# A change to a kernel

A Trainium2 kernel in raw Bass for eight cores. Each change is traced through the code before it is run; then its result is given, and at the end why.

## The inputs

From the reference program:

~~~python
kernel_name = 'mk_sandwich_d1_jaxref_1024_cb2dc1'
def setup_inputs(seed: int = 0):
    np.random.seed(seed)
    _w = jnp.asarray
    def _L0_attn_setup():
        import jax, jax.numpy as jnp
        import numpy as np
        import math
        H = 16
        HD = 64
        def get_slopes(n):
            def pow2(n):
                start = 2 ** (-2 ** (-(math.log2(n) - 3)))
                return [start * start ** i for i in range(n)]
            if math.log2(n).is_integer():
                return pow2(n)
            c = 2 ** math.floor(math.log2(n))
            return pow2(c) + get_slopes(2 * c)[0::2][:n - c]
        key = jax.random.key(seed)
        ks = jax.random.split(key, 6)
        b, n, d = (2, 2048, 1024)
        s = 1.0 / math.sqrt(d)
        return {'x': jax.random.normal(ks[0], (b, n, d), jnp.float32), 'Wq': jax.random.normal(ks[1], (d, d), jnp.float32) * s, 'Wk': jax.random.normal(ks[2], (d, d), jnp.float32) * s, 'Wv': jax.random.normal(ks[3], (d, d), jnp.float32) * s, 'Wo': jax.random.normal(ks[4], (d, d), jnp.float32) * s, 'bo': jnp.zeros((d,), jnp.float32)}
    _L0_attn_in = _L0_attn_setup()
    def _L0_ffn_setup():
        import jax, jax.numpy as jnp
        import numpy as np
        MANT_BITS = 8
        _PWL_X = jnp.linspace(-4.0, 4.0, 33, dtype=jnp.float32)
        _PWL_Y = 0.5 * _PWL_X * (1.0 + jax.lax.erf(_PWL_X / jnp.sqrt(jnp.float32(2.0))))
        def float2fix(x, mantissa_bits):
            s = jnp.float32(2.0 ** mantissa_bits)
            q = jnp.round(x * s) / s
            return x + jax.lax.stop_gradient(q - x)
        def pwlin_gelu_basic(x, mantissa_bits_in, mantissa_bits_out):
            xq = float2fix(x, mantissa_bits_in)
            y = jnp.interp(xq, _PWL_X, _PWL_Y)
            y = jnp.where(xq > 4.0, xq, jnp.where(xq < -4.0, jnp.float32(0.0), y))
            return float2fix(y, mantissa_bits_out)
        key = jax.random.key(seed)
        k_x, k_w1, k_b1, k_w2, k_b2 = jax.random.split(key, 5)
        dim, ff_dim = (1024, 4096)
        B, S = (32, 512)
        sc1 = 1.0 / np.sqrt(dim)
        sc2 = 1.0 / np.sqrt(ff_dim)
        return {'x': jax.random.normal(k_x, (B, S, dim), dtype=jnp.float32), 'w1': jax.random.uniform(k_w1, (dim, ff_dim), jnp.float32, -sc1, sc1), 'b1': jax.random.uniform(k_b1, (ff_dim,), jnp.float32, -sc1, sc1), 'w2': jax.random.uniform(k_w2, (ff_dim, dim), jnp.float32, -sc2, sc2), 'b2': jax.random.uniform(k_b2, (dim,), jnp.float32, -sc2, sc2)}
    _L0_ffn_in = _L0_ffn_setup()
    _d = {
        "L0_attn_x": _L0_attn_in["x"],
        "L0_attn_Wq": _L0_attn_in["Wq"],
        "L0_attn_Wk": _L0_attn_in["Wk"],
        "L0_attn_Wv": _L0_attn_in["Wv"],
        "L0_attn_Wo": _L0_attn_in["Wo"],
        "L0_attn_bo": _L0_attn_in["bo"],
        "L0_ffn_w1": _L0_ffn_in["w1"],
        "L0_ffn_b1": _L0_ffn_in["b1"],
        "L0_ffn_w2": _L0_ffn_in["w2"],
        "L0_ffn_b2": _L0_ffn_in["b2"],
    }
    _x0 = _d["L0_attn_x"]
    _d["L0_attn_x"] = jax.random.normal(jax.random.fold_in(jax.random.key(seed), 1), (4, 4096, 1024), dtype=_x0.dtype)
    del _x0
    return _d
~~~

## The kernel

This version passes the check below. Parts that the changes do not touch are left out, as marked.

~~~python
import contextlib
import itertools
import numpy as np
import ml_dtypes
import concourse.bass as bass
import concourse.mybir as mybir
from concourse.bass_utils import run_bass_kernel_spmd
F32 = mybir.dt.float32
BF16 = mybir.dt.bfloat16
I32 = mybir.dt.int32
AF = mybir.ActivationFunctionType
ALU = mybir.AluOpType
B, N, D = 4, 4096, 1024
H = 16
FF = 4096
NP = 16
MYN = NP * 128
NG = 4
HP = H // 2
SLOPES = [2.0 ** (-0.5 * (i + 1)) for i in range(H)]
MSHIFT = 12.0
RMAGIC = 12582912.0
SB0 = 16512
def build_nc():
    nc = bass.Bass("TRN2", target_bir_lowering=False)
    ap = lambda nm, shp, ty, kind: nc.dram_tensor(nm, shp, ty, kind=kind).ap()
    x_d = ap("x_full", [N, D], F32, "ExternalInput")
    wqkv_d = ap("wqkv", [3, HP, 128, 1024], F32, "ExternalInput")
    wo_d = ap("wo", [128, 8 * 1024], F32, "ExternalInput")
    w1_d = ap("w1", [32 * 128, 1024], F32, "ExternalInput")
    w2_d = ap("w2", [FF, D], F32, "ExternalInput")
    b1_d = ap("b1", [128, 32], F32, "ExternalInput")
    bo_d = ap("bo", [1, D], F32, "ExternalInput")
    b2_d = ap("b2", [1, D], F32, "ExternalInput")
    ident_d = ap("identc", [128, 128], BF16, "ExternalInput")
    mask_d = ap("maskc", [128, 256], BF16, "ExternalInput")
    bias_d = ap("biasc", [128, H * 16], F32, "ExternalInput")
    vfac_d = ap("vfacc", [128, H * 8], F32, "ExternalInput")
    zcol_d = ap("zcolc", [128, H * 16], BF16, "ExternalInput")
    sel_d = ap("selc", [128, 3], F32, "ExternalInput")
    out_d = ap("out", [MYN, D], F32, "ExternalOutput")
    x2_d = ap("x2scr", [MYN, D], F32, "Internal")
    w1b_d = ap("w1bf", [32 * 128, 1024], BF16, "Internal")
    ENG = ("sync", "tensor", "vector", "scalar", "gpsimd")
    ops = {e: [] for e in ENG}
    seen = {e: {} for e in ENG}
    own = {"tensor": "t", "vector": "v", "scalar": "s", "gpsimd": "g"}
    cnt = {s: 0 for s in own.values()}
    semh = {}
    def put(eng, fn, after=(), inc=False):
        need = {}
        for tok in after:
            if tok is not None and tok[1] > max(seen[eng].get(tok[0], 0), need.get(tok[0], 0)):
                need[tok[0]] = tok[1]
        seen[eng].update(need)
        todo = list(need.items())
        for s, v in todo[:-1]:
            ops[eng].append(lambda io, s=s, v=v: io.wait_ge(semh[s], v))
        last = todo[-1] if todo else None
        tok = None
        if inc:
            cnt[own[eng]] += 1
            tok = (own[eng], cnt[own[eng]])
        def run(io, last=last, fn=fn, tok=tok):
            i = fn(io)
            if last:
                i.wait_op(semh[last[0]], last[1], "sem-ge")
            if tok:
                i.then_inc(semh[tok[0]], 1)
        ops[eng].append(run)
        return tok
    def dma(eng, out, in_, sem, after=()):
        need = {}
        for tok in after:
            if tok is not None and tok[1] > max(seen[eng].get(tok[0], 0), need.get(tok[0], 0)):
                need[tok[0]] = tok[1]
        seen[eng].update(need)
        for s, v in need.items():
            ops[eng].append(lambda io, s=s, v=v: io.wait_ge(semh[s], v))
        cnt[sem] = cnt.get(sem, 0) + 16
        ops[eng].append(lambda io: io.dma_start(out=out, in_=in_).then_inc(semh[sem], 16))
        return (sem, cnt[sem])
    addr = {"at": SB0}
    def sb(nm, cols, ty, at=None):
        size = cols * (2 if ty == BF16 else 4)
        if at is None:
            at = addr["at"]
            addr["at"] = (at + size + 31) // 32 * 32
        return nc.alloc_sbuf_tensor_at(nm, [128, cols], ty, offset=at)
    ident = sb("ident", 128, BF16)
    mask = sb("mask", 256, BF16)
    biasT = sb("biasT", H * 16, F32)
    vfac = sb("vfac", H * 8, F32)
    zcol = sb("zcol", H * 16, BF16)
    sel = sb("sel", 3, F32)
    b1s = sb("b1s", 32, F32)
    borow = sb("borow", D, BF16)
    b2row = sb("b2row", D, BF16)
    b2all = sb("b2all", D, F32, addr["at"] - 4 * D)
    ones = sb("ones", 128, BF16)
    nhalf = sb("nhalf", 1, F32)
    q25 = sb("q25", 1, F32)
    NS = 4
    bst = [sb(f"bst{i}", 12, F32) for i in range(NS)]
    mv = [sb(f"mv{i}", 2, F32) for i in range(NS)]
    rs = [sb(f"rs{i}", 3, F32) for i in range(NS)]
    nm = [sb(f"nm{i}", 1, F32) for i in range(NS)]
    nmx = sb("nmx", NP, F32)
    zt = [sb(f"zt{i}", 4, F32) for i in range(2)]
    rz = [sb(f"rz{i}", 4, F32) for i in range(2)]
    X0 = addr["at"]
    R0 = X0 + 8 * 1024
    R1 = R0 + 32 * 1024
    R2 = R1 + 64 * 1024
    R3 = R2 + 16 * 1024
    K = 1024
    ctx = sb("ctx", NP * D, BF16, R0)
    xlT = sb("xlT", 8 * N, BF16, R1)
    K2 = [[sb(f"K2_{b}{h}", MYN, BF16, R3 + (b * 2 + h) * 4 * K) for h in range(2)] for b in range(2)]
    Q2 = [[sb(f"Q2_{b}{h}", MYN, BF16, R3 + (16 + (b * 2 + h) * 4) * K) for h in range(2)] for b in range(2)]
    VB = 32 * 2 * 66
    Vb = [sb(f"V{b}", VB, BF16, R3 + 32 * K + b * VB * 2) for b in range(2)]
    r = R3 + 32 * K + 2 * VB * 2
    Wb = [[sb(f"W{b}{k}", 1024, BF16, r + (b * 3 + k) * 2 * K) for k in range(3)] for b in range(2)]
    kst = [sb(f"kst{i}", 512, BF16, r + (12 + i) * K) for i in range(4)]
    P = [sb(f"P{i}", 1024, BF16, r + (16 + 2 * i) * K if i < 6 else X0 + 2 * (i - 6) * K) for i in range(8)]
    end_b = r + 28 * K
    NX = 8
    xst = [sb(f"xst{i}", D, F32, R0 + i * 4 * K) for i in range(NX)]
    xl = [sb(f"xl{i}", D, BF16, r + (16 + 2 * i) * K) for i in range(4)]
    bt = [sb(f"bt{i}", D, F32, R2 + i * 4 * K) for i in range(3)]
    bh = [sb(f"bh{i}", D, BF16, R2 + (12 + 2 * i) * K) for i in range(2)]
    w2s = sb("w2s", 32 * 1024, BF16, R1)
    wos = sb("wos", 8 * 1024, BF16, R2)
    xl2T = [sb(f"xl2T{g}", 8 * 512, BF16, X0 if g == 0 else R3 + (g - 1) * 8 * K) for g in range(NG)]
    ctxT = [sb(f"ctxT{i}", 1024, BF16, R3 + (70 + 2 * i) * K) for i in range(2)]
    ctxTe = [sb(f"ctxTe{i}", 1024, BF16, r + 2 * i * K) for i in range(2)]
    sume = [sb(f"sume{i}", D, F32, r + (4 + 4 * i) * K) for i in range(2)]
    xl2 = [sb(f"xl2_{i}", D, BF16, R3 + (74 + 2 * i) * K) for i in range(2)]
    x2 = [sb(f"x2_{i}", D, F32, R1 + (48 + 4 * i) * K) for i in range(4)]
    hq = sb("hq", 40 * 512, BF16, X0)
    x2in = [sb(f"x2in{i}", D, F32, R2 + 4 * i * K) for i in range(2)]
    osb = [sb(f"osb{i}", D, F32, R2 + (8 + 4 * i) * K) for i in range(2)]
    ot = [sb(f"ot{i}", D, F32, R3 + (70 + 4 * i) * K) for i in range(2)]
    w1s = [sb(f"w1s{i}", 1024, BF16, R3 + (62 + 2 * i) * K) for i in range(4)]
    slots = [R3 + (24 + i * 2) * K for i in range(19)]
    chain = lambda nm_, n, ty: [sb(f"{nm_}{i}", 512, ty, slots.pop(0)) for i in range(n)]
    cu, cs, cr = chain("cu", 2, I32), chain("cs", 3, I32), chain("cr", 4, I32)
    g0, g1, cy = chain("g0_", 4, F32), chain("g1_", 4, F32), chain("cy", 2, I32)
    assert max(end_b, R3 + 78 * K) <= 229368, max(end_b, R3 + 78 * K)
    stk = contextlib.ExitStack()
    e = stk.enter_context
    with stk:
        ps = lambda s, nm_, cols, ty: s.enter_context(nc.psum_tensor(nm_, [128, cols], ty))
        st_a = contextlib.ExitStack()
        pj_a = [ps(st_a, f"pja{i}", 512, F32) for i in range(3)]
        pT = [ps(st_a, f"pT{i}", 1024, BF16) for i in range(4)]
        st_a.close()
        st_b = contextlib.ExitStack()
        pj_b = ps(st_b, "pjb", 512, F32)
        acc = ps(st_b, "acc", 512, F32)
        S = [ps(st_b, f"S{i}", 1024, F32) for i in range(3)]
        st_b.close()
        st_e = contextlib.ExitStack()
        pjT = ps(st_e, "pjT", 1024, BF16)
        st_e.close()
        st_c = contextlib.ExitStack()
        pW = [ps(st_c, f"pW{i}", 1024, F32) for i in range(2)]
        pF = [ps(st_c, f"pF{i}", 512, F32) for i in range(2)]
        st_u = contextlib.ExitStack()
        pU = [ps(st_u, f"pU{i}", 1024, BF16) for i in range(2)]
        st_u.close()
        pF += [ps(st_c, f"pF{i}", 512, F32) for i in range(2, 4)]
        st_c.close()
        pO = pW
        t_load = {0: dma("sync", xst[0][:], x_d[0:128, :], "x0")}
        t_id = dma("sync", ident[:], ident_d, "id")
        for t in range(1, NX - 1):
            t_load[t] = dma("sync", xst[t][:], x_d[t * 128:(t + 1) * 128, :], f"x{t}")
        t_c = None
        for dst, src in ((vfac, vfac_d), (zcol, zcol_d), (mask, mask_d), (biasT, bias_d)):
            t_c = dma("sync", dst[:], src, "cl")
        def load_w(hp, after=()):
            t = None
            for k in range(3):
                t = dma("gpsimd", Wb[hp % 2][k][:], wqkv_d[k, hp], f"w{hp % 2}", after)
            return t
        t_w = {}
        put("vector", lambda io: io.memset(nhalf[:], -0.5))
        put("vector", lambda io: io.memset(q25[:], 0.25))
        put("vector", lambda io: io.memset(borow[:], 0.0))
        put("vector", lambda io: io.memset(b2row[:], 0.0))
        t_vset = put("vector", lambda io: io.memset(ones[:], 1.0), inc=True)
        sn = {"i": 0}
        slot_free = [[] for _ in range(NS)]
        def stats(halves, after):
            k = sn["i"] % NS
            sn["i"] += 1
            a = list(after) + slot_free[k]
            put("vector", lambda io: io.bn_stats(out=bst[k][:, 0:6], in_=halves[0]), after=a)
            t = put("vector", lambda io: io.bn_stats(out=bst[k][:, 6:12], in_=halves[1]), inc=True)
            return k, t
        def stats2(k, t, neg=False, eps=1e-5):
# ... lines 204 to 222 left out
        def ln_load(t):
            return dma("sync", xst[t % NX][:], x_d[t * 128:(t + 1) * 128, :], f"x{t % NX}",
                       [xfree[t % NX]])
        def ln_a(t, t_x):
            k, tk = stats((xst[t % NX][:, 0:512], xst[t % NX][:, 512:1024]), [t_x])
            return k, stats2(k, tk)
# ... lines 229 to 254 left out
        def proj_units(hp):
# ... lines 256 to 258 left out
            def kq(kind, blk):
# ... lines 260 to 268 left out
                for c in range(8):
# ... lines 270 to 273 left out
                    if c % 2 == 1 and c < 7:
                        yield 1
                if pjs["ev"] == "scalar":
                    t = put("scalar", lambda io: io.copy(out=kst[s][:], in_=pj[b][:]),
# ... lines 278 to 289 left out
                kq_t[hp, kind, blk] = t2
                yield 0
            def v(o, blk):
                b = pjn["i"] % len(pjs["banks"])
# ... lines 294 to 296 left out
                for i in range(4):
# ... lines 298 to 305 left out
                    if i < 3:
                        yield 1
                dst = zv[:, o, blk * 8:blk * 8 + 8, 0:64]
                f8 = (hp * 2 + o) * 8
                def evict(t=t):
                    pjfree[b] = v_t[hp, o, blk] = put("vector", lambda io: io.tensor_tensor(
                        out=dst, in0=pj[b][:].rearrange("p (t c) -> p t c", t=8),
                        in1=vfac[:, f8:f8 + 8].unsqueeze(2).broadcast_to([128, 8, 64]), op=ALU.mult),
                        after=[t, t_c, gate()], inc=True)
                if pjs["ev"] == "scalar":
                    evict_later.append(evict)
                else:
                    evict()
                yield 0
            def zfill():
                t = None
                for o in range(2):
                    z8 = (hp * 2 + o) * 16
                    t = put("gpsimd", lambda io, o=o, z8=z8: io.tensor_copy(
                        out=zv[:, o, :, 64:66].rearrange("p (g t) c -> p g t c", g=NG),
                        in_=zcol[:, z8:z8 + 16].rearrange("p (t c) -> p t c", c=2).unsqueeze(1)
                        .broadcast_to([128, NG, 8, 2])), after=[t_c, gate()], inc=True)
                v_t[hp, "z"] = t
                yield 0
            us = []
            for blk in range(NG):
# ... lines 332 to 386 left out
                    after=[p_t[i], t_c], inc=True)
        def av(i):
            hp, hh, g, js = steps[i]
            pb, h = hp % 2, hp * 2 + hh
            p = i % 8
            zv = Vb[pb][:].rearrange("p (o t x c) -> p o t x c", o=2, t=NP, x=2)
            first = True
            t = None
            todo = [(j, o, q) for j in js for o in range(2) for q in range(max(0, j - 4 * g), 4)]
            for j, o, q in todo:
                lastmm = (j, o, q) == todo[-1]
                at = o * 512 + put_at(g, j) + (q - max(0, j - 4 * g)) * 128
                t = put("tensor", lambda io, o=o, q=q, j=j, at=at, st=(j == 0 and first),
                        sp=(j == 4 * g + 3 and lastmm):
                        io.matmul(acc[:, q * 66:(q + 1) * 66], P[p][:, at:at + 128],
                                  zv[:, o, j, hh, :], start=st, stop=sp, skip_group_check=True),
                        after=[p_t[i], accfree[0], v_t[hp, 0, j // 4], v_t[hp, 1, j // 4], v_t[hp, "z"]]
                        if first else (), inc=lastmm)
                first = False
            Pfree[p] = t
            att_end[hp] = t
            if js[-1] < 4 * g + 3:
                return
            k = zn["i"] % 2
            zn["i"] += 1
            A3 = acc[:, 0:264].rearrange("p (q c) -> p q c", c=66)
            tz = put("vector", lambda io: io.tensor_copy(
                out=zt[k][:], in_=A3[:, :, 64]), after=[t], inc=True)
            tz = put("vector", lambda io: io.tensor_tensor(
                out=zt[k][:], in0=zt[k][:], in1=A3[:, :, 65], op=ALU.add), after=[tz], inc=True)
            tz = put("vector", lambda io: io.reciprocal(out=rz[k][:], in_=zt[k][:]), after=[tz], inc=True)
            c3 = ctx[:].rearrange("p (t c) -> p t c", t=NP)
            accfree[0] = put("vector", lambda io: io.tensor_tensor(
                out=c3[:, 4 * g:4 * g + 4, h * 64:(h + 1) * 64], in0=A3[:, :, 0:64],
                in1=rz[k][:].unsqueeze(2).broadcast_to([128, 4, 64]), op=ALU.mult),
                after=[tz], inc=True)
            ctx_t[hp, hh, g] = accfree[0]
        units = {hp: proj_units(hp) for hp in range(HP)}
        gen, pend = None, None
        def pieces(n, blocks):
            nonlocal gen
            for _ in range(n):
                if gen is None:
                    can = [hp for hp in (0, 1) if hp in t_w and units[hp] and units[hp][0][0] < blocks]
                    if not can:
                        return
                    gen = units[can[0]].pop(0)[2]
                if next(gen) != 1:
                    gen = None
        for t in range(32):
            k, t_r = ln_a(t, t_load[t])
            while evict_later:
                evict_later.pop(0)()
            if pend:
                ln_b(*pend)
            if t + NX - 1 < 32:
                t_load[t + NX - 1] = ln_load(t + NX - 1)
            if t in (2, 10):
                t_w[t // 10] = load_w(t // 10)
            pend = (t, k, t_r)
            if t > 8:
                pieces(4, (t - 1) // 8)
        ln_b(*pend)
        if gen:
            for _ in gen:
                pass
        for f in evict_later:
            f()
        t_ev0, t_ev1 = ("s", cnt["s"]), ("v", cnt["v"])
        t_bl = None
        for dst, src in ((sel, sel_d), (b1s, b1_d)):
            t_bl = dma("sync", dst[:], src, "bl")
        for i in range(3):
            t_bl = dma("sync", bt[0][i:i + 1, :], bo_d, "bl")
            t_bl = dma("sync", bt[1][i:i + 1, :], b2_d, "bl")
        p3 = slice(0, 3)
        bias_ops = [lambda io: io.tensor_scalar(
            out=b1s[:], in0=b1s[:], scalar1=256.0, scalar2=None, op0=ALU.mult),
            lambda io: io.tensor_scalar(
                out=bt[1][p3, :], in0=bt[1][p3, :], scalar1=256.0, scalar2=None, op0=ALU.mult)]
        for a, d in ((bt[0], borow), (bt[1], b2row)):
            bias_ops += [
                lambda io, a=a: io.tensor_copy(out=bh[0][p3, :], in_=a[p3, :]),
                lambda io, a=a: io.tensor_tensor(
                    out=a[p3, :], in0=a[p3, :], in1=bh[0][p3, :], op=ALU.subtract),
                lambda io, a=a: io.tensor_copy(out=bh[1][p3, :], in_=a[p3, :]),
                lambda io, a=a: io.tensor_tensor(
                    out=bt[2][p3, :], in0=a[p3, :], in1=bh[1][p3, :], op=ALU.subtract),
                lambda io: io.tensor_scalar(
                    out=bt[2][p3, :], in0=bt[2][p3, :], scalar1=sel[p3, 2:3], scalar2=None, op0=ALU.mult),
                lambda io: io.scalar_tensor_tensor(
                    out=bt[2][p3, :], in0=bh[1][p3, :], scalar=sel[p3, 1:2], in1=bt[2][p3, :],
                    op0=ALU.mult, op1=ALU.add),
                lambda io, d=d: io.scalar_tensor_tensor(
                    out=d[p3, :], in0=bh[0][p3, :], scalar=sel[p3, 0:1], in1=bt[2][p3, :],
                    op0=ALU.mult, op1=ALU.add)]
        t_b1 = t_bl
        C = {}
        t_x2s = {}
        x2free = [None] * 4
        EARLY = 2
        def c_load(j):
            C[j, "x"] = dma("sync", x2[j % 4][:], x_d[2 * j * 128:(2 * j + 1) * 128, :], f"xi{j % 4}",
                            x2free[j % 4])
        def c_sta(j):
            k, tk = stats((C[j, "sum"][:, 0:512], C[j, "sum"][:, 512:1024]), [C[j, "a"]])
            C[j, "k"] = k
            C[j, "r"] = stats2(k, tk)
            t = put("gpsimd", lambda io: io.tensor_scalar(
                out=rs[k][:, 2:3], in0=mv[k][:, 0:1], scalar1=-1.0, scalar2=None, op0=ALU.mult), inc=True)
            C[j, "nm"] = put("gpsimd", lambda io: io.tensor_tensor(
                out=nmx[:, j:j + 1], in0=rs[k][:, 2:3], in1=rs[k][:, 0:1], op=ALU.mult), after=[t], inc=True)
        def c_x2(j):
            b, k = j % 4, C[j, "k"]
            t = None
            for hf in range(2):
                sl = slice(hf * 512, (hf + 1) * 512)
                t = put("vector", lambda io, sl=sl: io.scalar_tensor_tensor(
                    out=x2[b][:, sl], in0=C[j, "sum"][:, sl], scalar=rs[k][:, 0:1], in1=x2[b][:, sl],
                    op0=ALU.mult, op1=ALU.add), after=[C[j, "x"], C[j, "r"]], inc=True)
            C[j, "read"] = t
            slot_free[k] = [t, C[j, "nm"]]
            t_x2s[j] = dma("sync", x2_d[j * 128:(j + 1) * 128, :], x2[b][:], f"xs{b}", [t])
            k2, tk = stats((x2[b][:, 0:512], x2[b][:, 512:1024]), [t])
            C[j, "k2"] = k2
            C[j, "r2"] = stats2(k2, tk, neg=True)
        def c_early(j):
            t = None
            for c in range(8):
                t = put("tensor", lambda io, c=c: io.transpose(
                    pjT[:, c * 128:(c + 1) * 128], ctx[:, j * D + c * 128:j * D + (c + 1) * 128], ident[:]),
                    after=[ctx_t[HP - 1, 1, 0], pjs["free"][0]] if c == 0 else (), inc=(c == 7))
            C[j, "left"] = t
            yield
            t = put("vector", lambda io: io.tensor_copy(out=ctxTe[j][:], in_=pjT[:]),
                    after=[t, proj_end], inc=True)
            pjs["free"][0] = C[j, "ct"] = t
            yield
            for hf in range(2):
                sl = slice(hf * 512, (hf + 1) * 512)
                for c in range(8):
                    put("tensor", lambda io, c=c, hf=hf: io.matmul(
                        pj_b[:], ctxTe[j][:, c * 128:(c + 1) * 128],
                        wos[:, c * 1024 + hf * 512:c * 1024 + (hf + 1) * 512],
                        start=(c == 0), stop=False),
                        after=[C[j, "ct"], pjs["free"][0], t_wo] if c == 0 else ())
                    if c == 3:
                        yield
                t = put("tensor", lambda io, sl=sl: io.matmul(
                    pj_b[:], ones[:], borow[:, sl], start=False, stop=True), after=[t_brow], inc=True)
                yield
                pjs["free"][0] = C[j, "a"] = put("vector", lambda io, sl=sl: io.tensor_copy(
                    out=sume[j][:, sl], in_=pj_b[:]), after=[t, proj_end], inc=True)
                if hf == 1:
                    C[j, "sum"] = sume[j]
                    c_sta(j)
                yield
            c_x2(j)
        t_w1 = {}
        def cast_w1(ft, after):
            t_w1[ft] = dma("gpsimd", w1b_d[ft * 128:(ft + 1) * 128, :], w1_d[ft * 128:(ft + 1) * 128, :],
                           "w1c", after)
        Sfree = [t_ev0] * 3
        pjs["banks"], pjs["free"], pjs["ev"] = [pj_b], [t_ev1], "vector"
        accfree[0] = t_ev1
        per = len(steps) // HP
        cost = lambda i: 0.19 + 2 * (512 - low(steps[i][2], steps[i][3])) * 0.00083
        todo = [(hp, n, u) for hp in range(HP) for _, n, u in units[hp]]
        left_of = {hp: len(units[hp]) for hp in range(HP)}
        rest = sum(n for _, n, _ in todo)
        t_w2, first_tiles = None, None
        until = len(steps) - 38
        behind = 0
        time_left = sum(cost(i) for i in range(until))
        gen, quota = None, 0.0
        def load_w2(f, sem, after):
            return dma("gpsimd", w2s[:, f * 1024:(f + 4) * 1024].rearrange("p (f d) -> p f d", f=4),
                       w2_d[f * 128:(f + 4) * 128, :].rearrange("(f p) d -> p f d", p=128), sem, after)
        def next_piece(i):
            nonlocal gen
            if gen is None:
                if not todo or behind < (todo[0][0] - 1) * per:
                    return 0
                gen = todo.pop(0)
            if next(gen[2]) != 1:
                hp, gen = gen[0], None
                left_of[hp] -= 1
                if left_of[hp] == 0 and hp + 2 < HP:
                    t_w[hp + 2] = load_w(hp + 2, [("t", cnt["t"])])
                return 2
            return 1
        for i in range(0, len(steps), 2):
            hp = steps[i][0]
            if 1 <= hp <= 4 and (i - per) % 8 == 0 and (i - per) // 8 < 32:
                cast_w1((i - per) // 8, [qk_t[i - 1]])
            qk(i)
            expo(i)
            qk(i + 1)
            expo(i + 1)
            if i:
                masked(i - 2)
                masked(i - 1)
            if i >= 8 and bias_ops:
                t_b1 = put("vector", bias_ops.pop(0), after=[t_b1], inc=True)
                if not bias_ops:
                    t_brow = t_b1
                    t_wo = dma("gpsimd", wos[:], wo_d, "wo", [t_brow])
            if rest > 0:
                quota += rest * (cost(i) + cost(i + 1)) / max(time_left, 1.0)
                time_left -= cost(i) + cost(i + 1)
            while quota >= 0.5:
                more = next_piece(i)
                if more == 0:
                    quota = min(quota, 1.0)
                    break
                quota -= 1
                rest -= 1
                if more == 2:
                    break
            if first_tiles:
                next(first_tiles, None)
            same = steps[behind][:3]
            while behind <= i - 3 and steps[behind][:3] == same:
                av(behind)
                behind += 1
            if rest == 0 and t_w2 is None:
                proj_end = ("t", cnt["t"])
                first_tiles = itertools.chain(*(c_early(j) for j in range(EARLY)))
                x2free = [[proj_end]] * 4
                for j in range(4):
                    c_load(j)
                for f in range(0, 24, 4):
                    t_w2 = load_w2(f, "w2", [proj_end])
        masked(len(steps) - 2)
        masked(len(steps) - 1)
        for i in range(behind, len(steps)):
            av(i)
        for _ in first_tiles:
            pass
        t_att = att_end[HP - 1]
        t_ctx = ("v", cnt["v"])
        ctx3 = ctx[:].rearrange("p (t c) -> p t c", t=NP)
        xl2T3 = [b[:].rearrange("p (c n) -> p c n", c=8) for b in xl2T]
        pUfree = [t_ctx, t_ctx]
        un = {"i": 0}
        pWfree = [t_ctx] * 2
        ctxTfree, xl2free = [t_ctx, t_ctx], [t_ctx, t_ctx]
        t_x2T = {}
        def c_transpose(src, ready):
            u = un["i"] % 2
            un["i"] += 1
            tm = None
            for c in range(8):
                tm = put("tensor", lambda io, c=c: io.transpose(
                    pU[u][:, c * 128:(c + 1) * 128], src[:, c * 128:(c + 1) * 128], ident[:]),
                    after=list(ready) + [pUfree[u]] if c == 0 else (), inc=(c == 7))
            return u, tm
        def c0(j):
            u, tm = c_transpose(ctx3[:, j, :], [t_ctx])
            te = put("scalar", lambda io: io.copy(out=ctxT[j % 2][:], in_=pU[u][:]),
                     after=[tm, ctxTfree[j % 2]], inc=True)
            pUfree[u] = te
            C[j, "ct"] = te
            C[j, "left"] = tm
        def c_wo(j):
            b, w = j % 2, j % 2
            t = None
            for c in range(8):
                for hf in range(2):
                    put("tensor", lambda io, c=c, hf=hf: io.matmul(
                        pW[w][:, hf * 512:(hf + 1) * 512], ctxT[b][:, c * 128:(c + 1) * 128],
                        wos[:, c * 1024 + hf * 512:c * 1024 + (hf + 1) * 512],
                        start=(c == 0), stop=False),
                        after=[C[j, "ct"], pWfree[w], t_wo] if c == 0 and hf == 0 else ())
            for hf in range(2):
                t = put("tensor", lambda io, hf=hf: io.matmul(
                    pW[w][:, hf * 512:(hf + 1) * 512], ones[:], borow[:, hf * 512:(hf + 1) * 512],
                    start=False, stop=True), after=[t_brow], inc=True)
            ctxTfree[b] = t
            C[j, "a"], C[j, "sum"] = t, pW[w]
        def c_xl(j):
            b, k = j % 4, C[j, "k2"]
            t = put("scalar", lambda io: io.activation(
                out=xl2[j % 2][:], in_=x2[b][:], func=AF.Identity, bias=nm[k][:], scale=rs[k][:, 0:1]),
                after=[C[j, "r2"], xl2free[j % 2]], inc=True)
            slot_free[k] = [t]
            C[j, "xl2"] = t
            x2free[b] = [t_x2s[j], t]
        def c_xt(j):
            b = j % 2
            u, tm = c_transpose(xl2[b], [C[j, "xl2"]])
            xl2free[b] = tm
            C[j, "xt"] = (u, tm)
        def c_xte(j):
            u, tm = C[j, "xt"]
            te = put("scalar", lambda io: io.copy(
                out=xl2T3[j // 4][:, :, (j % 4) * 128:(j % 4 + 1) * 128],
                in_=pU[u][:].rearrange("p (c n) -> p c n", c=8)), after=[tm], inc=True)
            pUfree[u] = te
            t_x2T[j] = te
        def c_parts(n):
            if EARLY <= n - 1 < NP:
                c_x2(n - 1)
                pWfree[(n - 1) % 2] = C[n - 1, "read"]
                yield
            if n + 1 < NP:
                c0(n + 1)
                yield
            if n < NP:
                c_wo(n)
                c_sta(n)
                yield
            if 0 <= n - 2 < NP:
                c_xl(n - 2)
                if n + 2 < NP:
                    c_load(n + 2)
                yield
            if 0 <= n - 3 < NP:
                c_xt(n - 3)
                yield
                c_xte(n - 3)
                yield
        w1free = [t_ctx] * 4
        pFfree = [t_ctx, t_ctx]
        pf = lambda n: n % 2 if n < 32 else n % 4
        t_hq = {}
        left = {}
        w1n = {"i": 0}
        t_w1l = {}
        order = [(g, ft) for g in range(NG) for ft in range(32)]
        def w1_load(n):
            s = n % 4
            ft = order[n][1]
            t_w1l[n] = dma("sync", w1s[s][:], w1b_d[ft * 128:(ft + 1) * 128, :], f"w1{s}",
                           [w1free[s], t_w1[31]])
        for n in range(4):
            w1_load(n)
        c0(EARLY)
        for n in range(EARLY, 7):
            for _ in c_parts(n):
                pass
        parts = itertools.chain(*(c_parts(n) for n in range(7, NP + 3)))
        n_parts = sum((0 <= n - 1 < NP) + (n + 1 < NP) + (n < NP) + (0 <= n - 2 < NP) + 2 for n in range(7, NP + 3))
        for done in range(1, 4):
            next(parts)
        places = hq[:].rearrange("p (s c) -> p s c", c=128)
        def place(g, ft):
            q, i = ft // 8, ft % 8
            c, h = i // 2, i % 2
            if g == 0:
                return 32 * (q + 1) + 4 * i, 1
            if g == 1:
                return (4 * i, 1) if q == 0 else (32 + 4 * i + q - 1, 32)
            if g == 2:
                if q == 0:
                    return 32 + 4 * i + 3, 32
                return (32 * q + 16 * h + c if c < 3 else 16 * h + q - 1), 4
            if q == 0:
                return (128 + 16 * h + c if c < 3 else 16 * h + 3), 4
            return (4 * (4 * h + q - 1) + c, 32) if c < 3 else (32 * q + 16 * h + 3, 4)
        def slots_of(g, ft):
            a, d = place(g, ft)
            return places[:, a:a + 3 * d + 1:d, :]
        def slot_of(g, ft, tl):
            a, d = place(g, ft)
            return places[:, a + tl * d, :]
        F = {}
        def f_mm(n):
            g, ft = order[n]
            b = pf(n)
            t = None
            for c in range(8):
                t = put("tensor", lambda io, c=c: io.matmul(
                    pF[b][:], w1s[n % 4][:, c * 128:(c + 1) * 128], xl2T3[g][:, c, :],
                    start=(c == 0), stop=(c == 7)),
                    after=[t_w1l[n], pFfree[b], t_x2T[4 * g + 3]] if c == 0 else (), inc=(c == 7))
                if c % 4 == 3 and c < 7:
                    yield
            w1free[n % 4] = t
            if n + 4 < len(order):
                w1_load(n + 4)
            F[n, "mm"] = t
            if n == 31:
                left[1, 0] = [t]
        def f_u(n):
            ft, b, k = order[n][1], pf(n), n % 2
            F[n, "u"] = put("scalar", lambda io: io.activation(
                out=cu[k][:], in_=pF[b][:], func=AF.Identity, bias=b1s[:, ft:ft + 1], scale=256.0),
                after=[F[n, "mm"], F.get((n - 2, "r"), t_ctx)], inc=True)
            pFfree[b] = F[n, "u"]
        def f_split(n):
            u, k, kr = n % 2, n % 3, n % 4
            F[n, "s"] = put("vector", lambda io: io.tensor_scalar(
                out=cs[k][:], in0=cu[u][:], scalar1=-64, scalar2=None, op0=ALU.bitwise_and),
                after=[F[n, "u"], F.get((n - 3, "g"))], inc=True)
            F[n, "r"] = put("vector", lambda io: io.tensor_scalar(
                out=cr[kr][:], in0=cu[u][:], scalar1=63, scalar2=None, op0=ALU.bitwise_and), inc=True)
        def f_g(n):
            k, kg = n % 3, n % 4
            put("scalar", lambda io: io.activation(
                out=g0[kg][:], in_=cs[k][:], func=AF.Gelu, bias=0.0, scale=1.0 / 256),
                after=[F[n, "s"], F.get((n - 4, "y"))])
            F[n, "g"] = put("scalar", lambda io: io.activation(
                out=g1[kg][:], in_=cs[k][:], func=AF.Gelu, bias=q25[:], scale=1.0 / 256), inc=True)
        def f_d(n):
            k = n % 4
            F[n, "d"] = put("vector", lambda io: io.tensor_tensor(
                out=g1[k][:], in0=g1[k][:], in1=g0[k][:], op=ALU.subtract),
                after=[F[n, "g"]], inc=True)
        def f_m(n):
            k = n % 4
            F[n, "m"] = put("vector", lambda io: io.scalar_tensor_tensor(
                out=g1[k][:], in0=cr[k][:], scalar=4.0, in1=g1[k][:], op0=ALU.mult, op1=ALU.mult),
                after=[F[n, "r"], F[n, "d"]], inc=True)
        def f_y(n):
            k = n % 4
            F[n, "y"] = put("vector", lambda io: io.scalar_tensor_tensor(
                out=cy[n % 2][:], in0=g0[k][:], scalar=256.0, in1=g1[k][:], op0=ALU.mult, op1=ALU.add),
                after=[F[n, "m"], t_hq.get(n - 2)], inc=True)
        def f_hq(n):
            g, ft = order[n]
            a = [F[n, "y"]] + ([C[ft // 2, "left"]] if g == 0 else left[g, ft // 8])
            src = cy[n % 2][:].rearrange("p (t c) -> p t c", t=4)
            t_hq[n] = put("scalar", lambda io: io.copy(out=slots_of(g, ft), in_=src), after=a, inc=True)
        t_x2l, x2infree, osbfree, otfree, pOfree = ({} for _ in range(5))
        def x2_load(j):
            t_x2l[j] = dma("sync", x2in[j % 2][:], x2_d[j * 128:(j + 1) * 128, :], f"xr{j % 2}",
                           [x2infree[j % 2], t_x2s[j]])
        def o_mm(g, tl):
            j = 4 * g + tl
            b = j % 2
            t = None
            halves = [(0,), (1,)] if j == NP - 1 else [(0, 1)]
            for hfs, ft in itertools.product(halves, range(32)):
                for hf in hfs:
                    t = put("tensor", lambda io, ft=ft, hf=hf: io.matmul(
                        pO[b][:, hf * 512:(hf + 1) * 512], slot_of(g, ft, tl),
                        w2s[:, ft * 1024 + hf * 512:ft * 1024 + (hf + 1) * 512],
                        start=False, stop=(ft == 31), skip_group_check=True),
# ... lines 826 to 828 left out
                if ft % 2 == 1:
                    yield
            if tl < 3:
                left[g + 1, tl + 1] = [t]
            else:
                left[g + 2, 0] = [t]
            F[j, "o"] = t
            yield
        def o_stat(j, hf, t):
            k = F[j, "ok"] = sn["i"] % NS
            sn["i"] += hf
            return put("vector", lambda io: io.bn_stats(
                out=bst[k][:, 6 * hf:6 * hf + 6], in_=osb[j % 2][:, hf * 512:(hf + 1) * 512]),
                after=slot_free[k] + [t], inc=True)
        def o_bias(j):
            pOfree[j % 2] = put("scalar", lambda io: io.copy(out=pO[j % 2][:], in_=b2all[:]),
                                after=[F[j - 2, "oa"] if j > 1 else pWfree[j]], inc=True)
        def o_a(j):
            b = j % 2
            t = None
            for hf in range(2):
                sl = slice(hf * 512, (hf + 1) * 512)
                t = put("vector", lambda io, sl=sl: io.tensor_scalar(
                    out=osb[b][:, sl], in0=pO[b][:, sl], scalar1=RMAGIC, scalar2=RMAGIC,
                    op0=ALU.add, op1=ALU.subtract), after=[F[j, "o", hf], osbfree[b]], inc=True)
                if j == NP - 1:
# ... lines 855 to 858 left out
        def o_b(j):
            b = j % 2
            if j == NP - 1:
                k, tk = F[j, "ok"], F[j, "oa"]
            else:
                k, tk = stats((osb[b][:, 0:512], osb[b][:, 512:1024]), [F[j, "oa"]])
            F[j, "ok"] = k
            t = stats2(k, tk, neg=True, eps=1e-5 * 65536.0)
            F[j, "or"] = put("gpsimd", lambda io: io.tensor_tensor(
                out=nm[k][:], in0=nm[k][:], in1=nmx[:, j:j + 1], op=ALU.add), after=[t], inc=True)
        def o_x(j):
            b, k = j % 2, F[j, "ok"]
            for hf in range(2) if j == NP - 1 else (0,):
                sl = slice(hf * 512, (hf + 1) * 512) if j == NP - 1 else slice(0, D)
                F[j, "ox", hf] = put("scalar", lambda io, sl=sl: io.activation(
                    out=ot[b][:, sl], in_=x2in[b][:, sl], func=AF.Identity, bias=nm[k][:], scale=1.0),
                    after=[F[j, "or"], t_x2l[j], otfree[b]], inc=True)
            x2infree[b] = F[j, "ox", hf]
            if j + 2 < NP:
                x2_load(j + 2)
        def o_c(j):
            b, k = j % 2, F[j, "ok"]
            for hf in range(2) if j == NP - 1 else (0,):
                sl = slice(hf * 512, (hf + 1) * 512) if j == NP - 1 else slice(0, D)
                t = put("vector", lambda io, sl=sl: io.scalar_tensor_tensor(
                    out=ot[b][:, sl], in0=osb[b][:, sl], scalar=rs[k][:, 0:1], in1=ot[b][:, sl],
                    op0=ALU.mult, op1=ALU.add), after=[F[j, "ox", hf], F[j, "or"]], inc=True)
                otfree[b] = dma("sync", out_d[j * 128:(j + 1) * 128, sl], ot[b][:, sl], f"o{b}", [t])
            osbfree[b] = t
            slot_free[k] = [t]
        late = []
        def tick():
            if late:
                late.pop(0)()
# ... lines 893 to 907 left out
        def ff1(n):
            for _ in f_mm(n):
                yield
            chain_step(n, order[n][0])
            tick()
            yield
        def fin(n):
            for i in range(1, 6):
                chain_step(n + i, order[n][0])
        def run(gen):
            for _ in gen:
                pass
        def both(a, b):
            a, b = iter(a), iter(b)
            da = db = False
            while not (da and db):
                if not da:
                    da = next(a, 0) == 0
                if not db:
                    db = next(b, 0) == 0
        def group1(g, fts):
            for ft in fts:
                yield from ff1(32 * g + ft)
        def group2(g, tl):
            yield from o_mm(g, tl)
            j = 4 * g + tl
            late.extend([lambda: o_a(j), lambda: o_b(j), lambda: None, lambda: o_x(j), lambda: o_c(j)])
# ... lines 935 to 969 left out
        for s in cnt:
            semh[s] = e(nc.semaphore(f"sem_{s}"))
        BLOCK = e(nc.Block())
        @BLOCK.sync
        def _(io):
            for f in ops["sync"]:
                f(io)
        @BLOCK.tensor
        def _(io):
            for f in ops["tensor"]:
                f(io)
        @BLOCK.vector
        def _(io):
            for f in ops["vector"]:
                f(io)
        @BLOCK.scalar
        def _(io):
            for f in ops["scalar"]:
                f(io)
        @BLOCK.gpsimd
        def _(io):
            for f in ops["gpsimd"]:
                f(io)
    return nc
_NC_CACHE = {}
def _constants(par):
    ident = np.eye(128, dtype=ml_dtypes.bfloat16)
    sl = np.array(SLOPES)
    idx = np.arange(16)
    p = np.arange(128)
    dist = 256.0 * (idx[None, None, :] - 12) + p[:, None, None] - 448.0
    biasc = (sl[None, :, None] / 8.0 * dist - MSHIFT).reshape(128, H * 16).astype(np.float32)
    fac = np.exp(sl / 8.0 * (128.0 if par == 0 else -128.0))
    third = np.where(np.arange(4) == 2, 1.0, 0.0)[None, None, :, None] * -256.0 * sl.reshape(HP, 1, 1, 2) / 8.0
    both = np.stack([np.ones(H), fac]).reshape(2, HP, 2).transpose(1, 0, 2)[:, :, None, :]
    vf = (both * np.exp(third)).astype(np.float32).reshape(1, H * 8)
    vfac = np.tile(vf, (128, 1))
    hi = vf.astype(ml_dtypes.bfloat16)
    lo = (vf - hi.astype(np.float32)).astype(ml_dtypes.bfloat16)
    zcol = np.tile(np.stack([hi, lo], 2).reshape(1, 16 * H), (128, 1))
# ... lines 1010 to 1051 left out
~~~

## The check

Each version is built for the chip and then run in the instruction-level simulator with its race detector on. The run must end, and the outputs must be finite and agree with the reference within bounds. A version can fail by a data race, a semaphore race, a deadlock, NaN or inf, wrong values, a read of memory that it has not written, or a refusal by the build. The simulator fills memory that was never written with NaN and refuses most reads of bytes that still belong to an earlier tile.

## Change 1, to the kernel above

~~~diff
--- before.py
+++ after.py
@@ -484,7 +484,7 @@
         C = {}
         t_x2s = {}
         x2free = [None] * 4
-        EARLY = 2
+        EARLY = 3
         def c_load(j):
             C[j, "x"] = dma("sync", x2[j % 4][:], x_d[2 * j * 128:(2 * j + 1) * 128, :], f"xi{j % 4}",
                             x2free[j % 4])
@@ -517,8 +517,7 @@
                     pjT[:, c * 128:(c + 1) * 128], ctx[:, j * D + c * 128:j * D + (c + 1) * 128], ident[:]),
                     after=[ctx_t[HP - 1, 1, 0], pjs["free"][0]] if c == 0 else (), inc=(c == 7))
             C[j, "left"] = t
-            yield
-            t = put("vector", lambda io: io.tensor_copy(out=ctxTe[j][:], in_=pjT[:]),
+            t = put("vector", lambda io: io.tensor_copy(out=ctxTe[j % 2][:], in_=pjT[:]),
                     after=[t, proj_end], inc=True)
             pjs["free"][0] = C[j, "ct"] = t
             yield
@@ -526,7 +525,7 @@
                 sl = slice(hf * 512, (hf + 1) * 512)
                 for c in range(8):
                     put("tensor", lambda io, c=c, hf=hf: io.matmul(
-                        pj_b[:], ctxTe[j][:, c * 128:(c + 1) * 128],
+                        pj_b[:], ctxTe[j % 2][:, c * 128:(c + 1) * 128],
                         wos[:, c * 1024 + hf * 512:c * 1024 + (hf + 1) * 512],
                         start=(c == 0), stop=False),
                         after=[C[j, "ct"], pjs["free"][0], t_wo] if c == 0 else ())
@@ -534,11 +533,10 @@
                         yield
                 t = put("tensor", lambda io, sl=sl: io.matmul(
                     pj_b[:], ones[:], borow[:, sl], start=False, stop=True), after=[t_brow], inc=True)
-                yield
                 pjs["free"][0] = C[j, "a"] = put("vector", lambda io, sl=sl: io.tensor_copy(
-                    out=sume[j][:, sl], in_=pj_b[:]), after=[t, proj_end], inc=True)
+                    out=sume[j % 2][:, sl], in_=pj_b[:]), after=[t, proj_end], inc=True)
                 if hf == 1:
-                    C[j, "sum"] = sume[j]
+                    C[j, "sum"] = sume[j % 2]
                     c_sta(j)
                 yield
             c_x2(j)
@@ -722,6 +720,9 @@
         for n in range(4):
             w1_load(n)
         c0(EARLY)
+        for j in range(EARLY - 2):
+            c_xl(j)
+            c_load(j + 4)
         for n in range(EARLY, 7):
             for _ in c_parts(n):
                 pass
~~~

### Trace

1. The hunks, in order.
 - `EARLY = 3`: three row tiles take the early path through `pjT`/`pj_b` instead of two. It also shifts `c0(EARLY)`, `range(EARLY, 7)` and the guard in `c_parts`.
 - `c_early`: the yield after the transposes goes, and the evacuation writes `ctxTe[j % 2]`.
 - The projection matmul reads `ctxTe[j % 2]`.
 - The yield before the `sume` copy goes, and the copy writes `sume[j % 2]`.
 - A new loop after `c0(EARLY)` runs `c_xl(0)` and `c_load(4)`. It touches `xl2[0]`, `x2[0]`, and `rs`/`nm` of the slot `C[0, "k2"]`.

2. Does tile 2 have its input? `c_early(2)` transposes `ctx` columns of row tile 2 after `ctx_t[HP - 1, 1, 0]`. The write `c3[:, 4 * g:4 * g + 4, ...]` with g = 0 covers tiles 0 to 3, so the token covers tile 2. `C[2, "left"]` is still set for `f_hq`.

3. Is `ctxTe[0]` overwritten while tile 0 still reads it? The copy for j = 2 waits on its own transposes' token. Those transposes follow all of tile 0's matmuls on TensorE, and the Trainium skill's TensorE page has matmuls complete in program order. The copy therefore starts after the last read.

4. Is `sume[0]` free? Its readers are `bn_stats` in `c_sta(0)` and the two `scalar_tensor_tensor` of `c_x2(0)`, all on VectorE. The new write is a VectorE copy that waits on a later TensorE token. For hf = 0 of tile 2 that matmul waited on `pjs["free"][0]`. That token is the evacuation of tile 2's transposes, a vector count later than `c_x2(0)`'s increments. The wait chain closes it.

5. Do the removed yields drop a wait? They are only places where the attention loop interleaves. The copy keeps `after=[t, proj_end]`, and the next matmuls keep `pjs["free"][0]`. Pieces per tile fall from 8 yields to 1 + 2·2 = 5, so three tiles give 15 yields against 16 before. The final `for _ in first_tiles` drains the rest in either case.

6. Are the `x2` buffers and their loads consistent? `c_load(0..3)` fill `x2[0..3]`, and tile 2 uses `x2[2]`. The new loop does `c_xl(0)`, which sets `x2free[0] = [t_x2s[0], t]`, then `c_load(4)` into `x2[0]` with those waits. `c_parts(3)` then does `c_xl(1)` and `c_load(5)`. Tile 4 is loaded exactly once.

7. The statistic slots have NS = 4, and `stats` takes `k = sn["i"] % NS` and waits on `slot_free[k]`. Call the first slot s0.
 - Tile 0: `c_sta(0)` takes s0; `c_x2(0)` takes s1 as `C[0, "k2"]`.
 - Tile 1: s2, then s3 as `C[1, "k2"]`.
 - Tile 2: `c_sta(2)` takes s0 again; `c_x2(2)` takes s1 again as `C[2, "k2"]`.
 
 For s0, `c_x2(0)` has set `slot_free[k] = [t, C[j, "nm"]]`, so that reuse is held.

8. Is s1 released before `c_x2(2)` takes it? The only release of a `k2` slot is in `c_xl`: `slot_free[k] = [t]`. `c_xl(0)` is emitted in the new loop after `c0(EARLY)`, whereas `c_x2(2)` is emitted inside `first_tiles`, drained before that. When `stats(...)` for tile 2 runs, `slot_free[s1]` still holds tokens from an earlier use. Nothing makes the new statistics wait for tile 0's reader, and nothing could, as that reader has not been emitted.

9. The old code for comparison: with EARLY = 2, `c_parts(2)` emitted `c_xl(0)` first, and `c_parts(3)` emitted `c_x2(2)`, so the release existed when s1 was reused. The change inverts that order for s1 only.

10. What does `c_xl(0)` read? `bias=nm[k][:], scale=rs[k][:, 0:1]` with k = s1, after `C[0, "r2"]`. That token belongs to tile 0's statistics, not tile 2's. `stats2(k2, tk, neg=True)` for tile 2 writes `mv`, `rs` and `nm` of s1 again.

11. Is tile 2's write ordered against this ScalarE read? `stats2`'s body is left out. In `c_sta`, a gpsimd op reads `mv[k]` with no `after`, and `c_x2` on VectorE waits on `C[j, "r"]`. This points to `stats2` having gpsimd ops that have already waited for the aggregation.
 `c_xl(0)` comes after the ScalarE copy of `c0(3)`, whose transposes wait on `t_ctx = ("v", cnt["v"])`. That covers VectorE work, the `bn_stats` of tile 2 included. It does not cover gpsimd work fed by that VectorE work unless VectorE has waited for it, directly or through another engine. The only gpsimd count asked for is tile 0's older value, if `r2` is a gpsimd token. No printed line makes ScalarE wait for `C[2, "r2"]` before `c_xl(0)`.

12. Could another path order it? If `masked` ran on gpsimd after `c_x2(2)`, its token would reach TensorE through `p_t` and then `t_ctx`. `masked` is left out, so this stays open. Then the write would precede the read, and `xl2[0]` would hold tile 0 normalised with tile 2's row statistics. That gives finite wrong values on 128 rows, off by a few percent before the FFN and partly evened out by the final normalisation.

13. The later slots: `c_sta(3)` takes s2, released by `c_x2(1)`. `c_x2(3)` takes s3 in `c_parts(4)`, after `c_xl(1)` in `c_parts(3)`. `c_sta(4)` takes s0, released by `c_x2(2)`. `c_x2(4)` takes s1 in `c_parts(5)`, after `c_xl(2)` in `c_parts(4)`. From tile 3 on the rotation is sound, and only the s1 reuse by tile 2 is out of order.

14. Remaining places: `xl2[0]` is written by `c_xl(0)` and next by `c_xl(2)`, which waits on `xl2free[0]` from `c_xt(0)` in `c_parts(3)`. `pWfree` starts at `t_ctx` for tiles 3 and 4, and `c_x2(3)` sets it for tile 5. No operand is new in kind and no buffer grows.

15. Weighing: the one fault is `c_x2(2)` reusing s1 while `c_xl(0)` still needs it. On every schedule the dependence from tile 0's read to tile 2's write is missing. On the printed waits, tile 2's `rs`/`nm` writes and the ScalarE read are not ordered, which the race detector should report first. If an unseen gpsimd wait orders them, the same fault shows as wrong values in row tile 0 instead. The forecast is a data race on `rs`/`nm` of the shared slot.

Verdict before the run: it fails with a data race (chance of passing: 9 in 100).

### Result

The version failed with a data race.

~~~text
RaceCondition: Single-core race (core 0)
READ(nm1_69) without proper synchronization with prior op WRITE(nm1_69) which is Pool instruction #171, but this READ is only synchronized with Pool instructions through #165.
Prior Instruction I-15748 :  PL TensorTensor wait:S[sem_g]>=103 out=[dt.float32@nm1_69_set:[[1, 128], [1, 1]]] in=[dt.float32@rs1_65_set+2:[[3, 128], [1, 1]], dt.float32@rs1_65_set:[[3, 128], [1, 1]]] op=AluOpType.mult  update:S[sem_g]++1
Current Instruction I-14918 : ACT Activation wait:S[sem_g]>=88 out=[dt.bfloat16@xl2_0_136_set:[[1024, 128], [1, 1024]]] in=[dt.float32@x2_0_138_set:[[1024, 128], [1, 1024]], dt.float32@nm1_69_set:[[1, 128], [1, 1]], dt.float32@rs1_65_set:[[3, 128], [1, 1]], 0] func=ActivationFunctionType.Identity  update:S[sem_s]++1
~~~

## Trying a fix

Step 8 found this fault and step 11 the missing wait. Slot 1 is s1: Pool #171 writes `nm1_69` for tile 2, while the ACT read in `c_xl(0)` asks only for `sem_g` 88 and is covered through Pool #165. Hoisting `c_xl(0)` would write `xl2[0]` over live `P` tiles, so more slots are tried instead.

~~~diff
--- before.py
+++ after.py
@@ -101,5 +101,5 @@
     nhalf = sb("nhalf", 1, F32)
     q25 = sb("q25", 1, F32)
-    NS = 4
+    NS = 6
     bst = [sb(f"bst{i}", 12, F32) for i in range(NS)]
     mv = [sb(f"mv{i}", 2, F32) for i in range(NS)]
~~~

Three early tiles take six distinct slots. `c_sta(3)` reuses slot 2's successor only after `c_x2(0)` released it, and `c_x2(3)` follows `c_xl(0)`; later tiles keep that order. Two slots add 320 bytes, taking `R3 + 78 * K` from 227488 to 227808, below 229368. Risks are a left-out line that relies on four slots, or a second race behind this one in the early path; both look small. Chance of passing: 88 in 100.

The patched version passed the check.

The run confirms that six slots end the race and that the build has room; the patched version was not run on a chip. The patch cures the fault and keeps all three early tiles, giving up 320 bytes per partition. The forecast's "reuses slot 2's successor" is false: `sn["i"]` is 32 there, so tile 0 starts at slot 2 and `c_sta(3)` takes slot 2 itself.

## Why change 1 failed

The deciding rule is the code's: reuse is held only by tokens already in `slot_free`. Before the change, the order of emission put the reader's token there in time: `c_parts(2)` emitted the reader before `c_parts(3)` took its slot again. A chip could be harmed: the read is emitted after the overwriting work, on another engine and with no wait for it, so tile 0 would likely be normalised with tile 2's statistics (not run).

The trace in hindsight. Steps 8 and 11 decided it and hold: tile 2 reuses the slot before `c_xl(0)` is emitted, and ScalarE asks only for tile 0's gpsimd count.

Recounted: 8 yields per tile become 5, so 15 against 16, and the slot rotation of steps 7 and 13 holds for four slots.

Step 11 inferred the gpsimd writes of the left-out `stats2`; I-15748 is such a write. Step 12 left open an ordering path through the left-out `masked`; coverage only through #165 settles that none reached the write. Its wrong-value size, "off by a few percent", was a guess and was not run. The trace named no second fault, and the patched version showed none.

To carry over. When work is moved earlier so that more items are in flight, count the rotating slots each item holds until its last reader, and check that the reader's release is emitted before the slot number comes round again.
